# Absolute weight sums for the ternary scales moved from the Vector engine to the Scalar engine

A Trainium2 kernel in raw Bass, reviewed for correctness before it was run.

## The reference

~~~python
import numpy as np
import jax
import jax.numpy as jnp
def _softmax(x, axis=-1):
    return jax.nn.softmax(x, axis=axis)
def _gelu(x):
    return jax.nn.gelu(x, approximate=True)
def _silu(x):
    return jax.nn.silu(x)
def _sigmoid(x):
    return jax.nn.sigmoid(x)
def _layernorm(x, axis=-1, eps=1e-05):
    m = jnp.mean(x, axis=axis, keepdims=True)
    v = jnp.var(x, axis=axis, keepdims=True)
    return (x - m) / jnp.sqrt(v + eps)
def _scatter_add(tgt, idx, src, axis=0):
    return tgt.at[idx].add(src)
def _segment_sum(src, seg, n):
    return jax.ops.segment_sum(src, seg, n)
kernel_name = 'mk_decoder_postln_d1_seqx_r4_5ae26f'
def setup_inputs(seed: int=0):
    np.random.seed(seed)
    _w = jnp.asarray
    def _rec_inputs():
        import jax
        import jax.numpy as jnp
        _rk = jax.random.key(seed)
        x = -0.0002928 + 1 * jax.random.normal(jax.random.fold_in(_rk, 1), (16, 112, 256), jnp.float32)
        _lenS = 112 - jax.random.randint(jax.random.fold_in(_rk, 7), (16,), 0, max(1, 112 // 4) + 1, jnp.int32)
        _lenS2 = 375 - jax.random.randint(jax.random.fold_in(_rk, 8), (16,), 0, max(1, 375 // 4) + 1, jnp.int32)
        _ctx_768P = jax.random.normal(jax.random.fold_in(_rk, 11), (16, 16, 192), jnp.float32)
        _ctx_768c = jax.random.dirichlet(jax.random.fold_in(_rk, 511), 0.3 * jnp.ones((16,), jnp.float32), (16, 375))
        _ctx_768t = jnp.einsum('bsk,bkd->bsd', _ctx_768c, _ctx_768P)
        _ctx_768t = _ctx_768t * jax.lax.rsqrt(jnp.mean(jnp.square(_ctx_768t)) + 1e-12) * 0.953939
        ctx_768 = 2.09791e-05 + 1.00001 * (_ctx_768t + 0.3 * jax.random.normal(jax.random.fold_in(_rk, 611), (16, 375, 192), jnp.float32))
        return (x, ctx_768)
    x, ctx_768 = _rec_inputs()
    def _L0_attn_setup():
        import jax, jax.numpy as jnp
        import numpy as np
        NUM_HEADS = 16
        GROUP_SIZE = 4
        DIM = 256
        HEAD_DIM = DIM // NUM_HEADS
        NUM_GROUPS = max(1, NUM_HEADS // GROUP_SIZE)
        SCALE = HEAD_DIM ** (-0.5)
        key = jax.random.key(seed)
        k1, k2, k3, k4, k5 = jax.random.split(key, 5)
        B, T = (1, 1024)
        x = jax.random.normal(k1, (B, T, DIM), dtype=jnp.float32)
        Wq = jax.random.normal(k2, (DIM, NUM_HEADS * HEAD_DIM), dtype=jnp.float32) * DIM ** (-0.5)
        Wk = jax.random.normal(k3, (DIM, NUM_GROUPS * HEAD_DIM), dtype=jnp.float32) * DIM ** (-0.5)
        Wv = jax.random.normal(k4, (DIM, NUM_GROUPS * HEAD_DIM), dtype=jnp.float32) * DIM ** (-0.5)
        Wo = jax.random.normal(k5, (NUM_HEADS * HEAD_DIM, DIM), dtype=jnp.float32) * DIM ** (-0.5)
        return {'x': x, 'Wq': Wq, 'Wk': Wk, 'Wv': Wv, 'Wo': Wo}
    _L0_attn_all = _L0_attn_setup()
    _L0_attn_in = {k: v for k, v in _L0_attn_all.items() if k in ('Wq', 'Wk', 'Wv', 'Wo')}
    del _L0_attn_all
    def _L0_xattn_setup():
        import jax, jax.numpy as jnp
        import numpy as np
        HEADS = 8
        DIM_HEAD = 128
        ATTN_MATRIX_SCALE = 1.5
        SCALE = DIM_HEAD ** (-0.5)
        def _split_heads(t):
            b, n, _ = t.shape
            t = t.reshape(b, n, HEADS, DIM_HEAD)
            return t.transpose(2, 0, 1, 3).reshape(HEADS, b * n, DIM_HEAD)
        key = jax.random.key(seed)
        ks = jax.random.split(key, 7)
        b, n, m = (2, 512, 512)
        qd, cd, inner = (256, 192, HEADS * DIM_HEAD)
        x = jax.random.normal(ks[0], (b, n, qd), dtype=jnp.float32)
        context = jax.random.normal(ks[1], (b, m, cd), dtype=jnp.float32)
        Wq = jax.random.normal(ks[2], (qd, inner), dtype=jnp.float32) * qd ** (-0.5)
        Wk = jax.random.normal(ks[3], (cd, inner), dtype=jnp.float32) * cd ** (-0.5)
        Wv = jax.random.normal(ks[4], (cd, inner), dtype=jnp.float32) * cd ** (-0.5)
        Wout = jax.random.normal(ks[5], (inner, qd), dtype=jnp.float32) * inner ** (-0.5)
        bout = jnp.zeros((qd,), dtype=jnp.float32)
        return {'x': x, 'context': context, 'Wq': Wq, 'Wk': Wk, 'Wv': Wv, 'Wout': Wout, 'bout': bout}
    _L0_xattn_all = _L0_xattn_setup()
    _L0_xattn_in = {k: v for k, v in _L0_xattn_all.items() if k in ('Wq', 'Wk', 'Wv', 'Wout', 'bout')}
    del _L0_xattn_all
    def _L0_ffn_setup():
        import jax, jax.numpy as jnp
        import numpy as np
        EMB = 256
        FF = 4 * EMB
        def _ternary(w):
            scale = jnp.maximum(jnp.mean(jnp.abs(w)), 1e-08)
            w_t = jnp.clip(jnp.round(w / scale), -1.0, 1.0)
            return w + jax.lax.stop_gradient(w_t - w)
        key = jax.random.key(seed)
        kx, k1, k2, kb1, kb2 = jax.random.split(key, 5)
        x = jax.random.normal(kx, (4, 512, EMB), dtype=jnp.float32)
        lim1 = 1.0 / np.sqrt(EMB)
        lim2 = 1.0 / np.sqrt(FF)
        W1 = jax.random.uniform(k1, (FF, EMB), jnp.float32, -lim1, lim1)
        b1 = jax.random.uniform(kb1, (FF,), jnp.float32, -lim1, lim1)
        W2 = jax.random.uniform(k2, (EMB, FF), jnp.float32, -lim2, lim2)
        b2 = jax.random.uniform(kb2, (EMB,), jnp.float32, -lim2, lim2)
        return {'x': x, 'W1': W1, 'b1': b1, 'W2': W2, 'b2': b2}
    _L0_ffn_all = _L0_ffn_setup()
    _L0_ffn_in = {k: v for k, v in _L0_ffn_all.items() if k in ('W1', 'b1', 'W2', 'b2')}
    del _L0_ffn_all
    return {'x': x, 'ctx_768': ctx_768, 'L0_attn_Wq': _L0_attn_in['Wq'], 'L0_attn_Wk': _L0_attn_in['Wk'], 'L0_attn_Wv': _L0_attn_in['Wv'], 'L0_attn_Wo': _L0_attn_in['Wo'], 'L0_xattn_Wq': _L0_xattn_in['Wq'], 'L0_xattn_Wk': _L0_xattn_in['Wk'], 'L0_xattn_Wv': _L0_xattn_in['Wv'], 'L0_xattn_Wout': _L0_xattn_in['Wout'], 'L0_xattn_bout': _L0_xattn_in['bout'], 'L0_ffn_W1': _L0_ffn_in['W1'], 'L0_ffn_b1': _L0_ffn_in['b1'], 'L0_ffn_W2': _L0_ffn_in['W2'], 'L0_ffn_b2': _L0_ffn_in['b2']}
def reference(x, ctx_768, L0_attn_Wq, L0_attn_Wk, L0_attn_Wv, L0_attn_Wo, L0_xattn_Wq, L0_xattn_Wk, L0_xattn_Wv, L0_xattn_Wout, L0_xattn_bout, L0_ffn_W1, L0_ffn_b1, L0_ffn_W2, L0_ffn_b2):
    import jax
    import jax.numpy as jnp
    def _L0_attn_ref(x, Wq, Wk, Wv, Wo):
        import jax, jax.numpy as jnp
        import numpy as np
        NUM_HEADS = 16
        GROUP_SIZE = 4
        DIM = 256
        HEAD_DIM = DIM // NUM_HEADS
        NUM_GROUPS = max(1, NUM_HEADS // GROUP_SIZE)
        SCALE = HEAD_DIM ** (-0.5)
        B, T, C = x.shape
        rep = NUM_HEADS // NUM_GROUPS
        q = (x @ Wq).reshape(B, T, NUM_HEADS, HEAD_DIM)
        k = (x @ Wk).reshape(B, T, NUM_GROUPS, HEAD_DIM)
        v = (x @ Wv).reshape(B, T, NUM_GROUPS, HEAD_DIM)
        k = jnp.repeat(k, rep, axis=2)
        v = jnp.repeat(v, rep, axis=2)
        scores = jnp.einsum('bqhd,bkhd->bhqk', q, k) * SCALE
        weights = jax.nn.softmax(scores, axis=-1)
        out = jnp.einsum('bhqk,bkhd->bqhd', weights, v)
        out = out.reshape(B, T, NUM_HEADS * HEAD_DIM)
        return out @ Wo
    def _L0_xattn_ref(x, context, Wq, Wk, Wv, Wout, bout):
        import jax, jax.numpy as jnp
        import numpy as np
        HEADS = 8
        DIM_HEAD = 128
        ATTN_MATRIX_SCALE = 1.5
        SCALE = DIM_HEAD ** (-0.5)
        def _split_heads(t):
            b, n, _ = t.shape
            t = t.reshape(b, n, HEADS, DIM_HEAD)
            return t.transpose(2, 0, 1, 3).reshape(HEADS, b * n, DIM_HEAD)
        b, n, _ = x.shape
        qh = _split_heads(jnp.einsum('bnq,qi->bni', x, Wq))
        kh = _split_heads(jnp.einsum('bmc,ci->bmi', context, Wk))
        vh = _split_heads(jnp.einsum('bmc,ci->bmi', context, Wv))
        sim = jnp.einsum('hid,hjd->hij', qh, kh) * SCALE
        mean = jnp.mean(sim, axis=-1, keepdims=True)
        sim = (sim - mean) * ATTN_MATRIX_SCALE + mean
        attn = jax.nn.softmax(sim, axis=-1)
        out = jnp.einsum('hij,hjd->hid', attn, vh)
        out = out.reshape(HEADS, b, n, DIM_HEAD).transpose(1, 2, 0, 3)
        out = out.reshape(b, n, HEADS * DIM_HEAD)
        return jnp.einsum('bni,iq->bnq', out, Wout) + bout
    def _L0_ffn_ref(x, W1, b1, W2, b2):
        import jax, jax.numpy as jnp
        import numpy as np
        EMB = 256
        FF = 4 * EMB
        def _ternary(w):
            scale = jnp.maximum(jnp.mean(jnp.abs(w)), 1e-08)
            w_t = jnp.clip(jnp.round(w / scale), -1.0, 1.0)
            return w + jax.lax.stop_gradient(w_t - w)
        h = jnp.einsum('bsd,fd->bsf', x, _ternary(W1)) + b1
        h = jax.nn.gelu(h, approximate=False)
        out = jnp.einsum('bsf,df->bsd', h, _ternary(W2)) + b2
        return out
    x = _layernorm(x + _L0_attn_ref(x, L0_attn_Wq, L0_attn_Wk, L0_attn_Wv, L0_attn_Wo), axis=-1)
    x = _layernorm(x + _L0_xattn_ref(x, ctx_768, L0_xattn_Wq, L0_xattn_Wk, L0_xattn_Wv, L0_xattn_Wout, L0_xattn_bout), axis=-1)
    x = _layernorm(x + _L0_ffn_ref(x, L0_ffn_W1, L0_ffn_b1, L0_ffn_W2, L0_ffn_b2), axis=-1)
    return x
_drawn_inputs = setup_inputs
def setup_inputs(seed=0):
    import zlib
    import numpy as np
    out = dict(_drawn_inputs(seed))
    spreads = {'L0_xattn_bout': (0.0, 0.1)}
    factors = {'L0_ffn_b1': 24.129, 'L0_ffn_b2': 64.0}
    for name, (base, spread) in spreads.items():
        noise = np.random.default_rng([zlib.crc32(name.encode()), seed]).standard_normal(out[name].shape)
        drawn = base * np.exp(spread * noise) if base else spread * noise
        out[name] = jnp.asarray(drawn.astype(out[name].dtype))
    for name, factor in factors.items():
        out[name] = (out[name] * factor).astype(out[name].dtype)
    return out
~~~

## The kernel before

This version passed the check below.

Parts that the change does not touch are left out, as marked.

~~~python
from contextlib import ExitStack
import concourse.bass as bass
from concourse import mybir
F32 = mybir.dt.float32
F16 = mybir.dt.float16
ALU = mybir.AluOpType
ACT = mybir.ActivationFunctionType
AX = mybir.AxisListType
P = 128
NB, T, D = 16, 112, 256
NT = NB * T
NH_S, NG, DH_S = 16, 4, 16
NJ = NH_S // NG
DPAD = 32
SC, CD = 375, 192
NKEY = NB * SC
NH, DH = 8, 128
INNER = NH * DH
FF = 4 * D
LN_EPS = 1e-5
WSCALE = 32.0
NKT = -(-NKEY // P)
LAST_KEYS = NKEY - (NKT - 1) * P
NKP = NKT * P
GT = 4
NGRP = -(-NKT // GT)
QB = 256
NQB = NT // QB
QT = QB // P
KC = GT * P
QC = 448
NQC = NT // QC
VW = 2 * DH + 1
OW = DH + 1
O_AT = (0, VW + 1)
SIM_SCALE = 1.5 * DH ** -0.5
LIFT = 5.545177444479562 / SIM_SCALE
WA_Q, WA_K, WA_V = 0, NJ * P, NJ * P + P
WA_N = WA_V + NG * DH_S
CH = 1000
W12 = D * FF // P
WP = W12 // 4
NBLK = NH * NQB
NF_ALL = NBLK * NGRP
LEAD, SLOTS = 17, 16
SUB_AHEAD, EXP_AHEAD, NEH, NEL = 4, 3, 4, 4
LAST_S = NGRP - 1
MAX_S = (NGRP - 1) - (LEAD - NGRP)
MAIN_G = 9
MAIN_T = MAIN_G * GT
NW = 12
def build(nc, xT, x, WA, Wo, ctxT, Wq, Wk, Wv, Wout, bout, W1T, b1, W2T, b2, o_dram, out):
    with ExitStack() as top:
        base = -(-nc.sbuf_base // 32) * 32
        SBUF = nc.sbuf_usable_end // 32 * 32 - base
        top.enter_context(nc.sbuf_tensor("slab", [P, SBUF // 4], F32))
        def at(off, name, shape, dt):
            return nc.alloc_sbuf_tensor_at(name, shape, dt, offset=base + off)
        def sem(name):
            return top.enter_context(nc.semaphore(name))
        psum = top.enter_context(nc.psum_tensor("psum", [P, 8, 512], F32))
        CTX = 15712
        WREG = CTX + 3 * NKP * 2
        VREG2 = WREG + 2 * NW * 256
        KREG = VREG2 + 18528
        VREG = KREG + 2 * NKP * 2
        VTAIL = VREG + 18528
        QREG = VTAIL + 5664
        RING = QREG + 2048
        EREG = RING + SLOTS * 4096
        RUN = EREG + (NEH + NEL) * 2048
        FOLD = RUN + 2048
        SMALL = FOLD + 1024
# ... lines 74 to 90 left out
        NRAW = len(raw)
        wout_hi, wout_lo = [at(VREG + 8192 + i * 4096, n, [P, NH, D], F16) for i, n in enumerate(("wout_hi", "wout_lo"))]
        w_dram = nc.dram_tensor("w_scratch", (NH, P, NW * DH), F16, kind="Internal").ap()
        t_dram = nc.dram_tensor("t_scratch", (4, P, W12), F16, kind="Internal").ap()
# ... lines 95 to 108 left out
        NTP = NT + 16
# ... lines 110 to 126 left out
        ones48 = at(FOLD + 1216, "ones48", [T, 3 * DH_S], F32)
        w1_32 = stage[0][:, :, :].rearrange("p k n -> p (k n)")
        wout32 = stage[1][:, :, :].rearrange("p k n -> p (k n)")
        wsplit = at(VREG2, "wsplit", [P, 2, W12], F16)
        w2_32 = at(VREG2 + 8192, "w2_32", [P, W12], F32)
        t12 = at(VREG + 8192, "t12", [P, 2, W12], F16)
        below = at(VREG, "below", [P, W12], F16)
        ones = at(EREG + 15584, "ones", [P, P], F32)
        sum_p = at(FOLD + 1408, "sum_p", [P, 8], F32)
        scale, above_of, below_of = [at(FOLD + 1440 + 32 * i, n, [P, 2], F32)
                                     for i, n in enumerate(("scale", "above_of", "below_of"))]
        s_w1, s_w2, s_wout = sem("a_w1"), sem("a_w2"), sem("a_wout")
        s_abs, s_total, s_t, s_tern, s_wl = sem("a_abs"), sem("a_total"), sem("a_t"), sem("a_ternary"), sem("a_wout_lo")
        s_tsave = sem("a_late_saved")
        SUMS = {6: 1, 7: 0}
# ... lines 142 to 152 left out
        (h_s, h_mx, h_st, h_exp, h_av, h_rd, h_nrm, h_wop, h_add, h_bn) = [
            sem("h_" + n) for n in ("s", "mx", "st", "exp", "av", "rd", "nrm", "wop", "add", "bn")]
        s_agg, s_sq = sem("l_agg"), sem("l_sq")
        l_n, l_t, l_hi, l_lo = [sem("l_" + n) for n in ("n", "t", "hi", "lo")]
        st_full, st_hi, st_free = sem("st_full"), sem("st_hi"), sem("st_free")
        NORMS = {11: (0, 1), 12: (2, 3), 13: (4, 5), 14: (6, 7), 15: (8, 9)}
        STATS = {8: 0, 10: 1, 13: 2}
        START = {b: [("k", b - 2)] for b in range(2, NB - 2)}
        START[13] += [("q", 0)]
        START[14] = [("q", 1)]
        N_START = NGRP + 2
        LATE_NORMS = {i: i + 9 for i in range(1, 7)}
# ... lines 165 to 193 left out
        LATE, LOW_AHEAD = NF_ALL - 14, 2
# ... lines 195 to 209 left out
        V_TAIL = {2: 9, 4: 10, 6: 11}
        V_NEXT = {2: 0, 4: 1, 6: 2}
        FILL_TAIL = {7: 9, 9: 10}
        K_NEXT = [{9: 0, 10: 1}, {0: 2, 1: 3, 3: 4, 4: 5, 9: 6, 10: 7}, {0: 8, 1: 9, 3: 10, 4: 11}]
# ... lines 214 to 236 left out
        ORDER = [(n, s) for n in range(-2, NBLK) for s in range(NGRP) if (n, s) >= (-2, NGRP - LEAD % NGRP)]
        SIDES = [(n, s, side_of(n, s)) for n, s in ORDER if side_of(n, s) is not None]
        DONE = {task: i + 1 for i, (n, s, task) in enumerate(SIDES)}
        def side_number(n, s):
            return sum((m, t) < (n, s) for m, t, task in SIDES)
        HEAD_SIDES = side_number(2 * NQB, 0) - side_number(NQB, 0)
# ... lines 243 to 250 left out
        TAIL = NF_ALL - 15
        O_TURN = {3 * i: i for i in range(5)}
        BIASED = {6 + 2 * i: i for i in range(5)}
        O_PROJECT = {3 * i + 3 + x: (i, range(*w)) for i in range(4) for x, w in enumerate(((0, 3), (3, 6), (6, 8)))}
        NTL, NF = NT // P, FF // P
        FIRST = (0, 4, 8, 12, NTL)
# ... lines 257 to 287 left out
        (t_bias, t_tr, t_hi, t_lo, t_wp, t_n, t_cp, t_n3, t_add, t_nt, t_yh, t_yl, t_f1, t_ge, t_hh, t_hl, t_f2, t_add2,
         t_bn, t_bn2, t_ag, t_sq, t_ag3, t_sq3, t_shift,
         t_n3a, t_last, t_out) = [
            sem("t_" + n) for n in ("bias", "tr", "hi", "lo", "wp", "n", "cp", "n3", "add", "nt", "yh", "yl", "f1", "ge",
                                    "hh", "hl", "f2", "add2", "bn", "bn2", "ag", "sq", "ag3", "sq3", "shift", "n3a", "last",
                                    "out")]
        with nc.Block() as block:
            @block.tensor
            def _(pe):
# ... lines 297 to 350 left out
                def project_first():
# ... lines 352 to 354 left out
                    for j in rows[0:3]:
                        chunk_products(0, j, [(wa_hi, yT_hi)], True, False)
                    pe.wait_ge(s_xs, 1)
                    for j in rows[0:3]:
                        chunk_products(0, j, [(wa_hi, yT_lo)], False, False)
                    pe.wait_ge(s_split, 8)
                    for j in rows[0:3]:
                        chunk_products(0, j, [(wa_lo, yT_hi)], False, True).then_inc(s_pj, 1)
                    for j in rows[3:5]:
                        chunk_products(0, j, [(wa_hi, yT_hi), (wa_hi, yT_lo), (wa_lo, yT_hi)], True,
                                       True).then_inc(s_pj, 1)
                def project_chunk(c):
                    pe.wait_ge(s_xs, c + 1)
                    for j in rows_of(c):
                        pe.wait_ge(s_pl, (c - 1) * 5 + rows_of(c - 1).index(j) + 1)
                        chunk_products(c, j, [(wa_hi, yT_hi), (wa_hi, yT_lo), (wa_lo, yT_hi)], True,
                                       True).then_inc(s_pj, 1)
                def project_values(half):
                    if half == 1:
# ... lines 374 to 381 left out
                def self_scores(b, r):
# ... lines 383 to 385 left out
                    for jj in range(2):
                        mm = pe.matmul(psum[:, maxima_bank(u) + jj, 0:NG * T].rearrange("p (g t) -> p g t", g=NG),
                                       lhsT=qs[:, 2 * r + jj, batch_tokens(b, P)], rhs=kb_hi[:, :, batch_tokens(b)],
                                       start=True, stop=True)
                    mm.then_inc(h_s, 1)
                def scores_turned(b, r):
# ... lines 392 to 476 left out
                def self_attention():
# ... lines 478 to 488 left out
                    for b in range(NB):
# ... lines 490 to 501 left out
                        if b == 8:
                            pe.wait_ge(s_abs, 9)
                            pe.matmul(psum[:, 6, 0:8], lhsT=ones[:, :], rhs=sum_p[:, :],
                                      start=True, stop=True).then_inc(s_total, 1)
                        scores_turned(b, 1)
                        if b + 1 < NB:
# ... lines 508 to 539 left out
                def spread(n, n_at):
# ... lines 541 to 543 left out
                    for t in range(QT):
                        mm = pe.matmul(psum[:, 6, t * P:(t + 1) * P],
                                       lhsT=row_max[:, t:t + 1].broadcast_to([P, P]), rhs=ident16[:, :],
                                       start=True, stop=True)
                    mm.then_inc(s_bc, 1)
                def o_transposes(i):
# ... lines 550 to 705 left out
            def _(a):
# ... lines 707 to 737 left out
                    else:
                        t = tiles_of(index)
                        if index == 0 and h == 1:
                            a.wait_ge(s_init, 3)
                        dst = v_of(h, index)[:, :, 0:DH]
                        src = psum[:, bank, 0:t * DH].rearrange("p (g d) -> p g d", g=t)
                    a.activation(dst, src, ACT.Copy, scale=1 / WSCALE).then_inc(s_half, 1)
                def store_output(n):
                    a.wait_ge(s_den, n + 1)
                    if n > 0:
                        a.wait_ge(s_od, n * 16)
                    for t in range(QT):
                        a.activation(o_buf[:, t, :], psum[:, 4 + n % 2, O_AT[t]:O_AT[t] + DH], ACT.Copy,
                                     scale=o_den[:, t:t + 1]).then_inc(s_oev, 1)
                def split_weights():
                    a.wait_ge(s_wa, 16)
                    for k in range(2):
                        a.activation(wa_hi[:, k, 0:WA_V].rearrange("p (m u d) -> p m u d", u=2, d=DH_S),
                                     wa32[:, k, 0:WA_V].rearrange("p (m e) -> p m e", e=DPAD)[:, :, 0:DH_S]
                                     .unsqueeze(2).broadcast_to([P, NJ * NG + NG, 2, DH_S]),
                                     ACT.Copy, scale=WSCALE).then_inc(s_split, 1)
                    a.activation(wa_hi[:, :, WA_V:WA_N], wa32[:, :, WA_V:WA_N], ACT.Copy,
                                 scale=WSCALE).then_inc(s_split, 1)
                def high_x(c):
                    cols = slice(c * QC, (c + 1) * QC)
                    a.wait_ge(s_x[c], 16)
                    a.activation(yT_hi[:, :, cols], x32[:, :, cols], ACT.Copy).then_inc(s_xa, 1)
                def evacuate_chunk(c):
                    cols = slice(c * QC, (c + 1) * QC)
                    a.wait_ge(s_pj, c * 5 + 1)
                    a.activation(kc_hi[:, cols], psum[:, NJ, 0:QC], ACT.Copy, scale=1 / WSCALE).then_inc(s_ph, 1)
                    a.wait_ge(s_ph, c * 5 + 1)
                    for g in range(NG):
                        of = slice(g * DPAD, (g + 1) * DPAD)
                        a.activation(kb_hi[of, g, cols], kc_hi[of, cols], ACT.Copy).then_inc(s_kd, 1)
                    for i, j in enumerate(rows_of(c)[1:]):
                        a.wait_ge(s_pj, c * 5 + i + 2)
                        a.activation(qs[:, j, cols], psum[:, j, 0:QC], ACT.Copy,
                                     scale=low_rows[:, 0:1]).then_inc(s_ph, 1)
                def exp_weights(b, r):
                    u = 2 * b + r
                    a.wait_ge(h_st, u + 1)
                    if u >= 3:
                        a.wait_ge(h_av, (u - 3) // 2 + 1)
                    a.activation(prob[u % 3][:, :, :, :].rearrange("p g j t -> p g (j t)"), psum[0:T, 2:4, 0:NJ * T],
                                 ACT.Exp, scale=DH_S ** -0.5).then_inc(h_exp, 1)
                def roots(i):
                    of = rstd[:, 4 * i:4 * i + 4]
                    a.wait_ge(s_agg, 6 * i + 5)
                    a.activation(of, of, ACT.Sqrt).then_inc(s_sq, 1)
                def norm_high(b):
                    a.wait_ge(l_t, b + 1)
                    a.activation(yT_hi[:, :, batch_tokens(b)],
                                 psum[:, 6, 0:2 * T].rearrange("p (k t) -> p k t", k=2),
                                 ACT.Copy).then_inc(l_hi, 1)
                def start_task(b, x):
                    what, index = START[b][x]
                    a.wait_ge(st_full, start_number(b, x) + 1)
                    if what == "q":
                        dst, src = q_hi[:, index, :], psum[:, 7, 0:QB]
                    else:
                        n = tiles_of(index) * P
                        dst, src = k_hi[:, index * KC:index * KC + n], psum[:, 7, 0:n]
                    a.activation(dst, src, ACT.Copy, scale=1 / WSCALE).then_inc(st_hi, 1)
                def self_attention():
                    split_weights()
                    for c in range(1, NQC):
                        high_x(c)
                    a.wait_ge(s_mask, 2)
                    a.wait_ge(s_zero, 5)
                    for c in range(NQC):
                        evacuate_chunk(c)
                    for b in range(NB):
                        norms = NORMS[b] if b in NORMS else ()
                        exp_weights(b, 0)
                        if b - 1 in STATS:
                            roots(STATS[b - 1])
                        exp_weights(b, 1)
                        if norms:
                            norm_high(norms[0])
                        if b in START:
                            start_task(b, 0)
                        if norms:
                            norm_high(norms[1])
                        if b in START and len(START[b]) > 1:
                            start_task(b, 1)
                def o_high(i):
                    a.wait_ge(t_tr, i + 1)
                    if i >= 2:
                        a.wait_ge(t_wp, i - 1)
                    a.activation(oT_hi[i % 2][:, :, :].rearrange("p (c h) t -> p c (h t)", c=2), psum[:, 0:2, :],
                                 ACT.Copy).then_inc(t_hi, 1)
                def second_root(c):
                    of = inv2[:, FIRST[c]:FIRST[c + 1]]
                    a.wait_ge(t_ag, FIRST[c + 1] + 2 * c + 1)
                    a.activation(of, of, ACT.Sqrt).then_inc(t_sq, 1)
                def third_root(c):
                    of = inv3[:, FIRST[c]:FIRST[c + 1]]
                    a.wait_ge(t_ag3, FIRST[c + 1] + 2 * c + 1)
                    a.activation(of, of, ACT.Sqrt).then_inc(t_sq3, 1)
                def n_high(p):
                    a.wait_ge(t_nt, p + 1)
                    a.activation(yT_hi[:, :, 2 * p * P:2 * (p + 1) * P],
                                 psum[:, 5, :].rearrange("p (k t) -> p k t", k=2), ACT.Copy).then_inc(t_yh, 1)
                def gelu(c, turns):
                    n_cols = columns(c)
                    for f in turns:
                        turn = c * NF + f
                        src = psum[:, 2 + turn % 3, 0:n_cols]
                        a.wait_ge(t_f1, turn + 1)
                        if turn >= 3:
                            a.wait_ge(t_hl, turn - 2)
                        ins = a.activation(h32[turn % 3][:, 0:n_cols], src, ACT.Gelu, bias=b1s[:, f:f + 1])
                        if f == 0 and c >= 2:
                            a.wait_ge(t_f2, pairs_before(c - 1))
                        if not cast_by_pool(c, f):
                            ins = a.activation(hT_hi[c % 2][:, f, 0:n_cols], src, ACT.Gelu, bias=b1s[:, f:f + 1])
                        ins.then_inc(t_ge, 1)
                self_attention()
                a.wait_ge(s_tsave, 32)
                number = 0
                for f, n, s in steps():
                    weights = f + EXP_AHEAD
                    if weights % 2 == 0 and 0 <= weights < NF_ALL:
                        exp_half(weights)
                    if ahead_of(n, s):
                        high_half(n, s, number)
                    if f + LEAD < NF_ALL:
                        keep_scores(f + LEAD)
                    task = side_of(n, s)
                    if task is not None and not behind(n, s) and not ahead_of(n, s):
                        high_half(n, s, number)
                    if 0 <= weights < NF_ALL:
                        exp_full(weights)
                    if task is not None:
                        if behind(n, s):
                            high_half(n, s, number)
                        number += 1
                    if s == 1 and n > 0:
                        store_output(n - 1)
                    if f + LEAD in LATE_NORMS:
                        norm_high(LATE_NORMS[f + LEAD])
                    if f + LEAD == 1:
                        roots(3)
                    if f - TAIL in O_TURN:
                        o_high(O_TURN[f - TAIL])
                store_output(NBLK - 1)
                def third_norms(c):
                    a.wait_ge(t_shift, c)
                    for i in tiles(c):
                        a.activation(res2[:, i, :], res2[:, i, :], ACT.Identity, bias=shift3[:, i:i + 1],
# ... lines 889 to 924 left out
            def _(v):
# ... lines 926 to 945 left out
                def rows_max(n):
                    v.wait_ge(s_turned, n * 16 + 16)
                    if n > 0:
                        v.wait_ge(s_bc, n)
                    v.tensor_reduce(row_max[:, :], fold_t[:, :, :, :].rearrange("p i t k -> p t i k"), AX.XY, ALU.max).then_inc(s_row, 1)
                def subtract(f):
                    n, s = f // NGRP, f % NGRP
# ... lines 953 to 955 left out
                    v.scalar_tensor_tensor(slot, slot, LIFT, psum[:, 6, 0:QB].unsqueeze(1).broadcast_to([P, t, QB]),
                                           ALU.add, ALU.subtract).then_inc(s_sub, 1)
                def invert_sums(n):
                    v.wait_ge(s_av, n * NGRP + NGRP)
# ... lines 960 to 962 left out
                def add_low(n):
                    v.wait_ge(s_oev, n * QT + QT)
                    v.scalar_tensor_tensor(o_buf[:, 0, :], psum[:, 4 + n % 2, OW:VW], o_den[:, 0:1], o_buf[:, 0, :],
                                           ALU.mult, ALU.add).then_inc(s_olo, 1)
                def low_weights(f):
                    n = cols_of(f % NGRP)
# ... lines 969 to 1006 left out
                def mask():
                    v.wait_ge(s_const, 1)
                    v.tensor_reduce(low_rows[:, :], ident[:, :].rearrange("p (g e) -> p g e", e=DPAD)[:, :, DH_S:DPAD],
                                    AX.XY, ALU.add).then_inc(s_mask, 1)
                    v.wait_ge(s_mask, 1)
                    v.tensor_scalar(low_rows[:, :], low_rows[:, :], 1 / WSCALE, None, ALU.mult).then_inc(s_mask, 1)
# ... lines 1013 to 1017 left out
                    v.scalar_tensor_tensor(kc_lo[:, cols], psum[:, NJ, 0:QC], 1 / WSCALE, kc_hi[:, cols],
                                           ALU.mult, ALU.subtract).then_inc(s_pl, 1)
                    for i, j in enumerate(rows_of(c)[1:]):
                        v.wait_ge(s_ph, c * 5 + i + 2)
                        v.scalar_tensor_tensor(qs[:, j, cols], psum[:, j, 0:QC], 1 / WSCALE,
                                               qs[:, j, cols], ALU.mult, ALU.subtract).then_inc(s_pl, 1)
                def evacuate_values(half):
                    v.wait_ge(s_vj, half + 1)
                    v.tensor_scalar(vs[:, 0:NB * NG * DPAD].rearrange("t (b g e) -> t b g e", b=NB, g=NG)
                                    [:, half * 8:half * 8 + 8, :, DH_S:DPAD],
                                    psum[0:T, values_bank(half), 0:512].rearrange("p (b g d) -> p b g d", b=8, g=NG),
                                    1 / WSCALE, None, ALU.mult).then_inc(s_v, 1)
                def maxima(b, r):
                    u = 2 * b + r
                    v.wait_ge(h_s, u + 1)
                    if b >= 2:
                        v.wait_ge(h_st, 2 * b - 2)
                    v.tensor_reduce(mx[b % 2][:, r, :].rearrange("p (j g) -> p j g", j=2),
                                    psum[0:T, maxima_bank(u):maxima_bank(u) + 2, 0:NG * T].rearrange(
                                        "p j (g t) -> p j g t", g=NG),
                                    AX.X, ALU.max).then_inc(h_mx, 1)
                def normalise(b):
                    out_t = [psum[:, 4, half * 2 * T:(half + 1) * 2 * T].rearrange("p (jj t) -> p jj t", jj=2)
                             for half in range(2)]
                    v.wait_ge(h_av, b + 1)
                    if b:
                        v.wait_ge(h_nrm, b)
                    v.reciprocal(rden[:, :, :], out_t[1]).then_inc(h_rd, 1)
                    v.wait_ge(h_rd, b + 1)
                    if b:
                        v.wait_ge(h_wop, b)
                    v.tensor_tensor(attT[:, :, :], out_t[0], rden[:, :, :], ALU.mult).then_inc(h_nrm, 1)
                def residual(b):
                    v.wait_ge(h_wop, b + 1)
                    v.tensor_tensor(res[:, b, :], psum[0:T, 5, 0:D], res[:, b, :], ALU.add).then_inc(h_add, 1)
                    v.wait_ge(h_add, b + 1)
                    v.bn_stats(stats[:, b, :], res[:, b, :]).then_inc(h_bn, 1)
                def statistics(i):
                    v.wait_ge(h_bn, 4 * i + 4)
                    for b in range(4 * i, 4 * i + 4):
                        v.bn_aggr(meanvar[:, b, :], stats[:, b, :]).then_inc(s_agg, 1)
                    v.wait_ge(s_agg, 6 * i + 4)
                    of = slice(4 * i, 4 * i + 4)
                    v.tensor_scalar(rstd[:, of], meanvar[:, of, 1], LN_EPS, None, ALU.add).then_inc(s_agg, 1)
                def inverse(i):
                    of = rstd[:, 4 * i:4 * i + 4]
                    v.wait_ge(s_sq, i + 1)
                    v.reciprocal(of, of).then_inc(s_agg, 1)
                    v.wait_ge(s_agg, 6 * i + 6)
                def norm_low(b):
                    v.wait_ge(l_hi, b + 1)
                    v.tensor_tensor(yT_lo[:, :, batch_tokens(b)],
                                    psum[:, 6, 0:2 * T].rearrange("p (k t) -> p k t", k=2),
                                    yT_hi[:, :, batch_tokens(b)], ALU.subtract).then_inc(l_lo, 1)
                def start_task(b, x):
                    what, index = START[b][x]
                    v.wait_ge(st_hi, start_number(b, x) + 1)
                    if what == "q":
                        ins = low_part(q_hi[:, index, :], q_lo[:, index, :], psum[:, 7, 0:QB])
                    else:
                        n = tiles_of(index) * P
                        cols = slice(index * KC, index * KC + n)
                        ins = low_part(k_hi[:, cols], k_lo[:, cols], psum[:, 7, 0:n])
                    ins.then_inc(st_free, 1)
                def weight_sums(i):
                    v.wait_ge((s_w1, s_w2)[i], 16)
                    for x in range(4):
                        v.tensor_reduce(sum_p[:, 4 * i + x:4 * i + x + 1], (w1_32, w2_32)[i][:, x * WP:(x + 1) * WP],
                                        AX.X, ALU.add, apply_absolute_value=True).then_inc(s_abs, 1)
                def thresholds():
                    v.wait_ge(s_total, 1)
                    v.wait_ge(s_abs, 9)
                    v.tensor_reduce(sum_p[:, 0:2], psum[:, 6, 0:8].rearrange("p (w x) -> p w x", w=2),
                                    AX.X, ALU.add).then_inc(s_t, 1)
                    v.wait_ge(s_t, 1)
                    v.tensor_scalar(scale[:, :], sum_p[:, 0:2], 1.0 / (D * FF), 1e-8,
                                    ALU.mult, ALU.max).then_inc(s_t, 1)
                    v.wait_ge(s_t, 2)
                    v.tensor_scalar(above_of[:, :], scale[:, :], 0.5, None, ALU.mult).then_inc(s_t, 1)
                    v.tensor_scalar(below_of[:, :], scale[:, :], -0.5, None, ALU.mult).then_inc(s_t, 1)
                def self_attention():
                    v.memset(ones[:, :], 1.0).then_inc(s_abs, 1)
                    mask()
                    split_x(0)
                    split_weights()
                    split_x(1)
                    negative()
                    evacuate_chunk(0)
                    split_x(2)
                    evacuate_chunk(1)
                    split_x(3)
                    maxima(0, 0)
                    evacuate_chunk(2)
                    maxima(0, 1)
                    evacuate_chunk(3)
                    v.wait_ge(s_zero, 5)
                    evacuate_values(0)
                    v.wait_ge(s_res, 16)
                    for b in range(NB):
                        norms = NORMS[b] if b in NORMS else ()
                        if b + 1 < NB:
                            maxima(b + 1, 0)
                        if b - 1 in STATS:
                            inverse(STATS[b - 1])
                        if b:
                            normalise(b - 1)
                        if b == 8:
                            thresholds()
                        if b + 1 < NB:
                            maxima(b + 1, 1)
                        if b == 0:
                            evacuate_values(1)
                        if norms:
                            norm_low(norms[0])
                        if b in START:
                            start_task(b, 0)
                        if b:
                            residual(b - 1)
                        if norms:
                            norm_low(norms[1])
                        if b in START and len(START[b]) > 1:
                            start_task(b, 1)
                        if b in SUMS:
                            weight_sums(SUMS[b])
                        if b in STATS:
                            statistics(STATS[b])
                    normalise(NB - 1)
                def o_low(i):
                    v.wait_ge(t_hi, i + 1)
                    v.tensor_tensor(oT_lo[i % 2][:, :, :].rearrange("p (c h) t -> p c (h t)", c=2), psum[:, 0:2, :],
                                    oT_hi[i % 2][:, :, :].rearrange("p (c h) t -> p c (h t)", c=2),
                                    ALU.subtract).then_inc(t_lo, 1)
                def first_residual(p):
                    of = res2[:, 2 * p:2 * p + 2, :]
                    v.wait_ge(t_bias, 2 * p + 2)
                    v.wait_ge(t_wp, 2 * p + 2)
                    v.scalar_tensor_tensor(of, psum[:, bank_of_projection(p), :].rearrange("p (i d) -> p i d", i=2),
                                           1 / WSCALE, of, ALU.mult, ALU.add).then_inc(t_add, 1)
                    v.wait_ge(t_add, p + 1)
                    for i in (2 * p, 2 * p + 1):
                        v.bn_stats(bn2[:, i, :], res2[:, i, :]).then_inc(t_bn, 1)
                def second_statistics(c):
                    v.wait_ge(t_bn, FIRST[c + 1])
                    for i in tiles(c):
                        v.bn_aggr(mean2[:, i, :], bn2[:, i, :]).then_inc(t_ag, 1)
                    v.wait_ge(t_ag, FIRST[c + 1] + 2 * c)
                    v.tensor_scalar(inv2[:, FIRST[c]:FIRST[c + 1]], mean2[:, FIRST[c]:FIRST[c + 1], 1], LN_EPS, None,
                                    ALU.add).then_inc(t_ag, 1)
                def second_norms(c):
                    of = inv2[:, FIRST[c]:FIRST[c + 1]]
                    v.wait_ge(t_sq, c + 1)
                    v.reciprocal(of, of).then_inc(t_ag, 1)
                    v.wait_ge(t_ag, FIRST[c + 1] + 2 * c + 2)
                    for i in tiles(c):
                        if i >= 4:
                            v.wait_ge(t_nt, (i - 4) // 2 + 1)
                            v.wait_ge(t_cp, i - 3)
                        v.tensor_scalar(norm2[i % 4][:, :], res2[:, i, :], mean2[:, i, 0:1], inv2[:, i:i + 1],
                                        ALU.subtract, ALU.mult).then_inc(t_n, 1)
                def n_low(p):
                    of = slice(2 * p * P, 2 * (p + 1) * P)
                    v.wait_ge(t_yh, p + 1)
                    v.tensor_tensor(yT_lo[:, :, of], psum[:, 5, :].rearrange("p (k t) -> p k t", k=2),
                                    yT_hi[:, :, of], ALU.subtract).then_inc(t_yl, 1)
                def hidden_low(c, turns):
                    n_cols = columns(c)
                    for f in turns:
                        turn = c * NF + f
                        v.wait_ge(t_ge, turn + 1)
                        if cast_by_pool(c, f):
                            v.wait_ge(t_hh, cast_number(c, f))
                        v.tensor_tensor(hT_lo[c % 2][:, f, 0:n_cols], h32[turn % 3][:, 0:n_cols],
                                        hT_hi[c % 2][:, f, 0:n_cols], ALU.subtract).then_inc(t_hl, 1)
                def second_residual(p):
                    of = res2[:, 2 * p:2 * p + 2, :]
                    v.wait_ge(t_f2, p + 1)
                    v.wait_ge(t_cp, 2 * p + 2)
                    v.tensor_tensor(of, psum[:, bank_of_output(p), :].rearrange("p (i d) -> p i d", i=2), of,
                                    ALU.add).then_inc(t_add2, 1)
                    v.wait_ge(t_add2, p + 1)
                    for i in (2 * p, 2 * p + 1):
                        v.bn_stats(bn3[:, i, :], res2[:, i, :]).then_inc(t_bn2, 1)
                def last_residual(i):
                    v.wait_ge(t_f2, i - 5)
                    v.wait_ge(t_cp, i + 1)
                    v.tensor_tensor(res2[:, i, :], output_of(i), res2[:, i, :], ALU.add).then_inc(t_add2, 1)
                    v.wait_ge(t_add2, i - 5)
                    v.bn_stats(bn3[:, i, :], res2[:, i, :]).then_inc(t_bn2, 1)
                def third_statistics(c):
# ... lines 1207 to 1210 left out
                    v.tensor_scalar(inv3[:, FIRST[c]:FIRST[c + 1]], mean3[:, FIRST[c]:FIRST[c + 1], 1], LN_EPS, None,
                                    ALU.add).then_inc(t_ag3, 1)
                def third_inverse(c):
                    of = inv3[:, FIRST[c]:FIRST[c + 1]]
# ... lines 1215 to 1322 left out
            def _(g):
                def add_bias(i):
                    if i == 0:
                        g.wait_ge(s_back, 16)
                        g.wait_ge(s_b2, 32)
                    g.tensor_tensor(res2[:, i, :], res2[:, i, :], bout_b[:, :], ALU.add).then_inc(t_bias, 1)
                def keep(c):
                    for i in tiles(c):
                        g.wait_ge(t_n, i + 1)
                        g.tensor_tensor(res2[:, i, :], norm2[i % 4][:, :], b2_b[:, :], ALU.add).then_inc(t_cp, 1)
                def cast(c, turns):
                    n_cols = columns(c)
# ... lines 1335 to 1402 left out
                g.wait_ge(s_t, 4)
                for i, (w32, temp) in enumerate(((w1_32, t12[:, 1, :]), (w2_32[:, :], below[:, :]))):
                    for x in range(4):
                        of = slice(x * WP, (x + 1) * WP)
                        run(g.tensor_scalar(t12[:, i, of], w32[:, of], above_of[:, i:i + 1], None, ALU.is_gt))
                        run(g.tensor_scalar(temp[:, of], w32[:, of], below_of[:, i:i + 1], None, ALU.is_lt))
# ... lines 1409 to 1450 left out
            def _(sp):
# ... lines 1452 to 1455 left out
                for i, task in enumerate(tasks):
# ... lines 1457 to 1471 left out
                    if i == 7:
                        sp.wait_ge(s_wsave, 16)
                        sp.dma_start(w2_32[:, :].rearrange("p (k n) -> p k n", k=FF // P),
                                     W2T.rearrange("(k p) n -> p k n", p=P)).then_inc(s_w2, 16)
                sp.wait_ge(s_staged, len(tasks) - 1)
                sp.dma_start(stage[1][:, :, :].rearrange("p k n -> p (k n)").rearrange("p (h n) -> p h n", h=NH),
                             Wout.rearrange("(h d) n -> d h n", d=DH)).then_inc(s_wout, 16)
                sp.wait_ge(s_staged, len(tasks))
                sp.dma_start(stage[0][:, :, :], W1T.rearrange("(k p) n -> p k n", p=P)).then_inc(s_w1, 16)
                sp.wait_ge(s_wl, 1)
                sp.dma_start(t_dram[2:4].rearrange("i p n -> p i n"), wsplit[:, :, :]).then_inc(s_tsave, 16)
# ... lines 1483 to 1550 left out
def kernel(**inputs):
# ... lines 1552 to 1570 left out
    for name, a in laid.items():
        arrays["in_" + name] = np.ascontiguousarray(a)
        args[name] = nc.dram_tensor("in_" + name, a.shape, mybir.dt.from_np(a.dtype), kind="ExternalInput").ap()
    o_dram = nc.dram_tensor("o_scratch", (NT, NH * VW), F32, kind="Internal").ap()
    out = nc.dram_tensor("out_dram", (NT, D), F32, kind="ExternalOutput").ap()
# ... lines 1576 to 1579 left out
~~~

## The change

The ternary feed-forward weights need the mean absolute value of W1 and W2, which the Vector engine used to reduce during batches 6 and 7 of self-attention. The change gives that work to the Scalar engine: four `ACT.Abs` activations per matrix, each over 512 columns, with `accum_out` delivering the row sums into `sum_p`. The elementwise result is not wanted and goes to PSUM bank 6, which is idle at that point. The semaphore `s_abs`, the cross-partition matmul and `thresholds` stay as they were, and the Vector engine gains time.

~~~diff
--- before.py
+++ after.py
@@ -798,8 +798,13 @@
                     else:
                         n = tiles_of(index) * P
                         dst, src = k_hi[:, index * KC:index * KC + n], psum[:, 7, 0:n]
                     a.activation(dst, src, ACT.Copy, scale=1 / WSCALE).then_inc(st_hi, 1)
+                def weight_sums(i):
+                    a.wait_ge((s_w1, s_w2)[i], 16)
+                    for x in range(4):
+                        a.activation(psum[:, 6, 0:WP], (w1_32, w2_32)[i][:, x * WP:(x + 1) * WP], ACT.Abs,
+                                     accum_out=sum_p[:, 4 * i + x:4 * i + x + 1]).then_inc(s_abs, 1)
                 def self_attention():
                     split_weights()
                     for c in range(1, NQC):
                         high_x(c)
@@ -820,8 +825,10 @@
                         if norms:
                             norm_high(norms[1])
                         if b in START and len(START[b]) > 1:
                             start_task(b, 1)
+                        if b in SUMS:
+                            weight_sums(SUMS[b])
                 def o_high(i):
                     a.wait_ge(t_tr, i + 1)
                     if i >= 2:
                         a.wait_ge(t_wp, i - 1)
@@ -1078,13 +1085,8 @@
                         n = tiles_of(index) * P
                         cols = slice(index * KC, index * KC + n)
                         ins = low_part(k_hi[:, cols], k_lo[:, cols], psum[:, 7, 0:n])
                     ins.then_inc(st_free, 1)
-                def weight_sums(i):
-                    v.wait_ge((s_w1, s_w2)[i], 16)
-                    for x in range(4):
-                        v.tensor_reduce(sum_p[:, 4 * i + x:4 * i + x + 1], (w1_32, w2_32)[i][:, x * WP:(x + 1) * WP],
-                                        AX.X, ALU.add, apply_absolute_value=True).then_inc(s_abs, 1)
                 def thresholds():
                     v.wait_ge(s_total, 1)
                     v.wait_ge(s_abs, 9)
                     v.tensor_reduce(sum_p[:, 0:2], psum[:, 6, 0:8].rearrange("p (w x) -> p w x", w=2),
@@ -1136,10 +1138,8 @@
                         if norms:
                             norm_low(norms[1])
                         if b in START and len(START[b]) > 1:
                             start_task(b, 1)
-                        if b in SUMS:
-                            weight_sums(SUMS[b])
                         if b in STATS:
                             statistics(STATS[b])
                     normalise(NB - 1)
                 def o_low(i):
~~~

## The check

The check is the build for the chip, then a run in the instruction-level simulator with its race detector on. The run must end, and the outputs must be finite and agree with the reference within bounds. The ways it can end:

A. it passes
B. a data race: two accesses to the same memory (SBUF, PSUM or DRAM) that nothing orders, a PSUM bank conflict among them
C. a semaphore race: a wait that different increments can meet, or an increment or clear that is not ordered with a wait and can change what the wait sees
D. deadlock or hang: instructions wait on each other for ever, whether the build finds the cycle, the simulator stops, or the run times out
E. NaN or inf turns up in an output or on the way
F. wrong values: finite, but they differ from the reference by more than the check allows
G. a read of memory that was never written or still holds another tile's data, or an access out of bounds
H. the build refuses the kernel: no space, an operand or instruction that the hardware rules do not allow, or a check of the builder such as low-precision accumulation
I. the chip stops the program with an error

## The review, before the run

**Scratch in PSUM bank 6.** This is the riskiest new access. `WP = W12 // 4` is 2048 / 4 = 512, so `psum[:, 6, 0:WP]` is exactly one fp32 bank and stays inside it.
- Other users visible in self-attention are the total matmul at `b == 8`, the `thresholds` read, and the norm transposes. `NORMS` starts those at batch 11.
- `maxima_bank` and `values_bank` are hidden. A score pair needs two adjacent banks. Turned scores hold 2 and 3, the attention output 4, the Wo product 5, and start tasks hold 7 from batch 2. Only 0 and 1 remain as a pair, so bank 6 can serve scores only in the first batches.
- An early Vector read of bank 6 precedes the scalar write at batch 6. `exp_weights(6, ...)` waits `h_st`, which follows later Vector maxima.
- After the write, the total matmul waits `s_abs` at 9, so it follows the last scalar write.

**Write after write on one engine.** The four activations of one call overwrite the same 512 columns with no wait between them. This place deserves the least trust.
- Nobody reads the data, and the Trainium skill (PSUM page) calls the ScalarE queue strict FIFO. The measured same-engine hazard in the VectorE page is read after write, which does not occur here.
- The existing code already relies on in-order completion: in `gelu` one increment on the second activation covers the earlier `h32` write.
- Against this, the author guards same-engine reuse elsewhere, as in `v.wait_ge(h_nrm, b)` before `rden` is rewritten. A detector that demands completion before any overwrite by the same engine would report a race.

**`s_abs` counts.** The Vector memset of `ones` gives 1 and the two scalar calls give 4 each, total 9. Both visible waits ask for 9, so each needs every increment. The change of producer creates no ambiguous intermediate value.

**`sum_p`.** Each activation writes its own column, `4 * i + x`, covering 0 to 7. PE reads after 9. The Vector overwrite of `sum_p[:, 0:2]` waits `s_total` and `s_abs`, so it follows the scalar writes and the PE read. `sum_p` begins at FOLD+1408, exactly where `ones48` ends.

**Weight buffers.** The scalar reads wait `s_w1` or `s_w2` at 16. Pool reads the same buffers only after `s_t` reaches 4, downstream of the sums. Later reuse that depended on the Vector sums still follows through `s_total` and `s_t`.

**Deadlock.** PE at batch 8 needs the scalar engine to finish batch 7. That needs `h_st` of batch 7, `h_av` of batch 6 and the start task of batch 7. The old Vector position, also after `start_task(7, 0)`, already required that start task and `h_av` of batch 6. `scores_turned(7, 1)` precedes batch 8 in PE order. The visible scalar self-attention code does no staging, so the w1 and w2 loads do not appear to depend on it.

**Operands.** Input and output are fp32, the output is a 4-byte PSUM write by ScalarE, and the accumulator target is an fp32 [P, 1] column. `Abs` sits in every table set according to the ScalarE page. `Exp` and `Sqrt` already run without an explicit bias.

**Numerics.** `Abs` is exact, and sums of 512 positive fp32 values differ from the old ones only by rounding. A relative shift of about 1e-7 in the scale would move an expected 0.01 or fewer of the 262144 ternary decisions. If `accum_out` added to old contents, `sum_p` would be wrong, but the normal meaning is the row sum of this instruction.

The hidden bank functions and the detector's rule for same-engine overwrites remain open. The first is bounded by the bank census. The second is argued from in-order completion.

Chances: A 0.57, B 0.31, C 0.02, D 0.02, E 0.01, F 0.02, G 0.02, H 0.02, I 0.01.
Forecast: A

## The result

The version failed with a data race.

~~~text
RaceCondition: Single-core race (core 0)
WRITE(psum) without proper synchronization with prior op WRITE(psum) which is Activation instruction #62, but this WRITE is only synchronized with Activation instructions through #59.
Prior Instruction I-22778 : ACT Activation wait:S[a_w2]>=16 out=[dt.float32@psum_set+3072:[[4096, 128], [1, 512]], dt.float32@sum_p_101_set+4:[[8, 128], [1, 1]]] in=[dt.float32@w2_32_97_set:[[2048, 128], [1, 512]], 0, 1, 0] func=ActivationFunctionType.Abs  update:S[a_abs]++1
Current Instruction I-22779 : ACT Activation out=[dt.float32@psum_set+3072:[[4096, 128], [1, 512]], dt.float32@sum_p_101_set+5:[[8, 128], [1, 1]]] in=[dt.float32@w2_32_97_set+512:[[2048, 128], [1, 512]], 0, 1, 0] func=ActivationFunctionType.Abs  update:S[a_abs]++1
~~~

## The repair

A later version passed the same check. Against the failing version:

~~~diff
--- before.py
+++ after.py
@@ -796,18 +796,19 @@
                     if what == "q":
                         dst, src = q_hi[:, index, :], psum[:, 7, 0:QB]
                     else:
                         n = tiles_of(index) * P
                         dst, src = k_hi[:, index * KC:index * KC + n], psum[:, 7, 0:n]
                     a.activation(dst, src, ACT.Copy, scale=1 / WSCALE).then_inc(st_hi, 1)
                 def weight_sums(i):
                     a.wait_ge((s_w1, s_w2)[i], 16)
                     for x in range(4):
+                        a.wait_ge(s_abs, 1 + 4 * (1 - i) + x)
                         a.activation(psum[:, 6, 0:WP], (w1_32, w2_32)[i][:, x * WP:(x + 1) * WP], ACT.Abs,
                                      accum_out=sum_p[:, 4 * i + x:4 * i + x + 1]).then_inc(s_abs, 1)
                 def self_attention():
                     split_weights()
                     for c in range(1, NQC):
                         high_x(c)
                     a.wait_ge(s_mask, 2)
                     a.wait_ge(s_zero, 5)
                     for c in range(NQC):
~~~

## Why

The fault is in the new Scalar `weight_sums`. Its loop over `x` issues four activations, and all four write the same scratch, `psum[:, 6, 0:WP]`. No wait stands between them. The only wait, `a.wait_ge((s_w1, s_w2)[i], 16)`, comes before the loop and concerns the weight load. Each activation adds one to `s_abs`, but nothing in this function waits for that count.

The tool's message fits this exactly.
- Both outputs are `psum_set+3072`, and 6 × 512 = 3072, so the place is bank 6, 512 columns from the start.
- The accumulators are `sum_p` + 4 and + 5, which is `4 * i + x` with i = 1 and x = 0, then 1. `SUMS = {6: 1, 7: 0}` puts that call in batch 6, so this is the first pair of scratch writes in the kernel.
- The number 62 can be counted from the visible Scalar code. `split_weights` issues 3 activations and `high_x` 3. The four `evacuate_chunk` calls issue 9 each (five rows a chunk, as `c * 5` shows), giving 42.
- Batches 0 to 6 add 14 exponentials and 5 start tasks (batches 2 to 6), giving 61. Number 62 is therefore the activation with x = 0.
- On the same count, 59 is the first exponential of batch 6. The Scalar engine's later waits in that batch prove completion up to there. Which PE wait carries that proof lies in lines left out.

Activation 63 thus starts with nothing to show that 62 has finished writing. The detector did not accept program order on one engine as an order between these two writes.

The old `tensor_reduce` had no such overlap. It wrote only its own column of `sum_p`. The scratch came with the `accum_out` form, which writes a full elementwise result as well.

The repair is the line `a.wait_ge(s_abs, 1 + 4 * (1 - i) + x)`.
- For i = 1 the waits are 1, 2, 3, 4, and for i = 0 they are 5, 6, 7, 8. The leading 1 is the Vector memset of `ones`.
- Each count includes the memset and every earlier sum, and no further increment can exist before the wait passes. So a wait for 1 + k proves that all k earlier sums are complete.
- The waits for 2, 3, 4 and for 6, 7, 8 remove the fault, since they separate the writes inside a call.
- The wait for 1 orders only the memset, which does not touch bank 6.
- The wait for 5 separates the two calls. The waits of batch 7 may already have ordered that pair. No run shows it without this wait.

The repair creates a real order and does not merely hide the pair from the detector. As far as the visible code shows, the order has no effect on any value, though. Nothing visible reads the scratch, the next visible user of bank 6 is the total matmul with `start=True`, and the four accumulator columns are distinct. Separate scratch for each activation might also avoid the overlap, not run.

The evidence does not show whether the failing version would have produced correct outputs, because the run stopped at this pair. The later version passed the same check with the wait as its only difference, so bank 6, the `Abs` function, the counts on `s_abs` and the accumulator columns hold up in that check.

## On a chip

Probably only the checker objects: the code discards the scratch, so the order in which two Scalar writes land there changes no result. The Trainium skill (PSUM page) calls the ScalarE queue strict FIFO and describes bank collisions between different engines and between TensorE row tiles, while both writers here are ScalarE. Nothing shown measures overlapping writes of two ScalarE instructions on a chip, so this is an inference.

## The review in hindsight

The review found the very pair, wrote "This place deserves the least trust", and even described the outcome: a detector that demands completion "would report a race". It gave B 0.31 and then chose A, so it named the cause and picked another letter.

The step that went wrong is "The existing code already relies on in-order completion: in `gelu` one increment on the second activation covers the earlier `h32` write." That shows something else: a signal on a later compute instruction vouches for earlier ones of the same engine, once somebody waits for it. In `weight_sums` nobody on the Scalar engine waits before the next overwrite. `gelu` itself guards its reuse of `h32` with `a.wait_ge(t_hl, turn - 2)`.

"Nobody reads the data" was also taken as a defence. It bears on the result, not on whether two writes are ordered.

The code gave a strong hint before any run. `v.wait_ge(h_nrm, b)` in `normalise` makes the Vector engine wait for its own earlier instruction before it rewrites `rden`. `a.wait_ge(s_ph, c * 5 + 1)` makes the Scalar engine wait for its own write. These guard a rewrite after a read and a read after a write, so they point to the rule without stating it for two bare writes. The review quoted the first of these as counter-evidence and then set it aside, although it offered no visible case of an unguarded overwrite on one engine.

## What to carry to other kernels

When a reduction is replaced by an instruction that also writes a full elementwise result, treat the throw-away output as a buffer with writers to be ordered. Two overlapping writes to it from one engine were reported as a race here, although nothing visible reads the data; check that a semaphore wait or an explicit drain before the second write proves the first complete. Do not take a late increment that covers earlier instructions as proof of order: it does not order an overwrite until the overwriting engine waits for it, directly or through other engines.
